# A change to a kernel

A Trainium2 kernel in raw Bass. Each change is traced through the code before it is run; then its result is given, and at the end why.

## The inputs

From the reference program:

~~~python
kernel_name = 'mk_flamingo_gated_d2_seqx_r4_0a4cf0'
~~~

The reference program's inputs, by name, type and shape:

~~~text
x: float32 [2, 1024, 256]
ctx_1024: float32 [2, 77, 256]
mask_BxS2_bf0: bool [2, 77]
g_xattn: float32 [2]
g_ffn: float32 [2]
L0_xattn_Wq: float32 [256, 256]
L0_xattn_bq: float32 [256]
L0_xattn_Wk: float32 [256, 256]
L0_xattn_bk: float32 [256]
L0_xattn_Wv: float32 [256, 256]
L0_xattn_bv: float32 [256]
L0_ffn_w_gate: float32 [768, 256]
L0_ffn_w_up: float32 [768, 256]
L0_ffn_w_down: float32 [256, 768]
L1_xattn_Wq: float32 [256, 256]
L1_xattn_bq: float32 [256]
L1_xattn_Wk: float32 [256, 256]
L1_xattn_bk: float32 [256]
L1_xattn_Wv: float32 [256, 256]
L1_xattn_bv: float32 [256]
L1_xattn_Wo: float32 [256, 256]
L1_xattn_bo: float32 [256]
L1_xattn_logit_scale: float32 [16]
L1_xattn_bias_table: float32 [257, 16]
L1_ffn_w_red: float32 [256, 16]
L1_ffn_wg: float32 [8, 16]
L1_ffn_W1: float32 [8, 256, 512]
L1_ffn_b1: float32 [8, 512]
L1_ffn_W2: float32 [8, 512, 256]
L1_ffn_b2: float32 [8, 256]
~~~

## The kernel

This version passes the check below. Parts that the changes do not touch are left out, as marked.

~~~python
import numpy as np
import concourse.bass as bass
from concourse import mybir
from contextlib import ExitStack
F32 = mybir.dt.float32
BF16 = mybir.dt.bfloat16
I16 = mybir.dt.int16
U16 = mybir.dt.uint16
I32 = mybir.dt.int32
U8 = mybir.dt.uint8
ALU = mybir.AluOpType
ACT = mybir.ActivationFunctionType
AX = mybir.AxisListType
ds = bass.ds
P = 128
NB, S, D = 2, 1024, 256
NT = NB * S // P
TB = S // P
KEYS = 77
CH = D // P
H, HD = 16, 16
HK = H * KEYS
HQ = 4
HQK = HQ * KEYS
NQ = H // HQ
VE = HD + 1
F = 768
FJ = F // P
BLK = 32
QB = 512
NQB = NB * S // QB
E, HID, G = 8, 512, 16
HJ = HID // P
NS = NT + E - 1
MAXD = 128
NEAR = 2
EXT = NEAR * P + KEYS - 1
ROW = D + 4
NMR, RSTD, COEF, IDC = D, D + 1, D + 2, D + 3
EPS = 1e-5
MAGIC = 1.5 * 2.0 ** 23
QMAX = 32767.0
TINY = 1e-12
NEG = -(2.0 ** 126)
NOWHERE = 1 << 20
class Signals:
    def __init__(self, sem):
# ... lines 48 to 60 left out
        self.consts = sem("consts")
# ... lines 62 to 142 left out
        self.mv_c = sem("mv_c")
        self.rstd_c = sem("rstd_c")
# ... lines 145 to 147 left out
        self.near_sb = sem("near_sb")
# ... lines 149 to 161 left out
        self.x3_done = sem("x3_done")
        self.mv_d = sem("mv_d")
        self.rstd_d = sem("rstd_d")
        self.y_d = sem("y_d")
        self.y4T_ps = sem("y4T_ps")
        self.y4T_sb = sem("y4T_sb")
        self.lg_ps = sem("lg_ps")
        self.lg_sb = sem("lg_sb")
        self.lx_sb = sem("lx_sb")
        self.ex_sb = sem("ex_sb")
        self.oh_sb = sem("oh_sb")
        self.cnt_ps = sem("cnt_ps")
        self.pos_sb = sem("pos_sb")
        self.scattered = sem("scattered")
        self.rows_in0 = sem("rows_in0")
        self.rows_in1 = sem("rows_in1")
        self.ys_sb = sem("ys_sb")
        self.ysT_ps = sem("ysT_ps")
        self.ysT_sb = sem("ysT_sb")
        self.h_ps = sem("h_ps")
        self.hb_sb = sem("hb_sb")
        self.gelu_sb = sem("gelu_sb")
        self.hT_ps = sem("hT_ps")
        self.hT_sb = sem("hT_sb")
        self.eo_ps = sem("eo_ps")
        self.res_sb = sem("res_sb")
        self.rows_out0 = sem("rows_out0")
        self.rows_out1 = sem("rows_out1")
        self.dve_step = sem("dve_step")
        self.act_step = sem("act_step")
        self.pool_step = sem("pool_step")
        self.dve_past = sem("dve_past")
        self.pool_past = sem("pool_past")
class Chain:
    def __init__(self, eng, sem):
        self.eng, self.sem, self.base, self.n = eng, sem, 0, 0
    def mark(self, ins):
        self.n += 1
        ins.then_inc(self.sem, 1)
        return self.base + self.n
    def link(self, ins):
        self.eng.wait_ge(self.sem, self.mark(ins))
    def enter(self, i, per):
        self.done, self.per = self.base + self.n, per
        self.base, self.n = self.done + i * per, 0
    def leave(self, times):
        assert self.n == self.per, (self.n, self.per)
        self.base, self.n = self.done + times * self.per, 0
def flamingo_kernel(nc, a, out):
    ctx = ExitStack()
    with ctx:
        def sb(name, shape, dt=F32):
            return ctx.enter_context(nc.sbuf_tensor(name, shape, dt))
        def sem(name):
            return ctx.enter_context(nc.semaphore(name))
        bank = [ctx.enter_context(nc.psum_tensor(f"bank{i}", [P, 512], F32)) for i in range(8)]
        pb = [b[:, :] for b in bank]
        rows_d = nc.dram_tensor("sorted_rows", [NS * P, ROW], F32).ap()
        ext_d = nc.dram_tensor("bias_by_distance", [H, EXT], F32).ap()
        X = sb("x_rows", [P, NT, ROW])
        XI = X[:, :, :].bitcast(I32)
        YT = sb("yT", [P, CH, NB * S])
        BIGG = sb("big_g", [P, FJ * NB * S])
        BIGU = sb("big_u", [P, FJ * NB * S])
        TMP = sb("tmp", [P, 6144])
        FW = sb("ffn_w", [P, 4608])
        GT = BIGG[:, :].rearrange("p (j n) -> p j n", j=FJ)
        UT_ = BIGU[:, :].rearrange("p (j n) -> p j n", j=FJ)
        def part(reg, off, shape, dt=F32):
            n = int(np.prod(shape[1:]))
            words = n if dt in (F32, I32) else n // 2
            v = reg[0:shape[0], off:off + words]
            if dt != F32:
                v = v.bitcast(dt)
            if len(shape) == 3:
                v = v.rearrange("p (a b) -> p a b", a=shape[1])
            if len(shape) == 4:
                v = v.rearrange("p (a b c) -> p a b c", a=shape[1], b=shape[2])
            return v
        ident = sb("ident", [P, P])
# ... lines 242 to 244 left out
        before = sb("before", [P, P], BF16)
        headof = sb("headof", [P, 8])
        expand = part(BIGU, 10880, [H, D])
        mhalf = sb("mhalf", [P, 4])
        half = sb("half", [E, 1])
        ids = sb("ids", [P, NT], I32)
        slot_i = part(BIGG, 4608, [P, NS, E - 1], I32)
        slot = sb("slot", [P, NS, E - 1])
        rank_i = part(BIGG, 4800, [P, E], I32)
# ... lines 254 to 256 left out
        CTX = part(BIGU, 8192, [KEYS, NB, D])
# ... lines 258 to 263 left out
        CTXT = part(BIGU, 8960, [P, CH, NB * KEYS])
# ... lines 265 to 274 left out
        stat = sb("stat", [P, 4, 6])
        mv = sb("mv", [P, 4, 2])
        ve = sb("ve", [P, 4])
        rstd = sb("rstd", [P, 4])
# ... lines 279 to 281 left out
        WN = part(BIGG, 0, [P, 18 * 8, BLK])
        WUT = part(FW, 0, [P, CH, F])
        WGT = part(FW, CH * F, [P, CH, F])
        WDT = part(FW, 2 * CH * F, [P, FJ, D])
# ... lines 286 to 294 left out
        HF = 3 * QB
# ... lines 296 to 316 left out
        KBD = sb("k_blockdiag", [P, NB * CH * 8, KEYS])
# ... lines 318 to 320 left out
        CM = sb("const_rows", [4, NB, HK], BF16)
# ... lines 322 to 326 left out
        BN = part(TMP, 1024, [P, NEAR * 3, HK], BF16)
# ... lines 328 to 335 left out
        WR = part(BIGU, 11136, [P, CH, G])
        WRT = part(BIGU, 11168, [G, D])
# ... lines 338 to 341 left out
        WGNT = sb("wgnT", [G, E])
        GM = sb("gm", [P, CH, E])
        W1 = part(BIGG, 0, [P, E * CH, HID])
        W2 = part(BIGU, 0, [P, E * HJ, D])
        B1 = part(FW, 0, [P, E * HID])
        B2 = part(TMP, 0, [P, E * D])
        y4 = part(BIGG, 8192, [P, 4, D])
        y4T = part(BIGG, 9216, [P, 4, D])
        LG = part(BIGU, 8192, [P, NT, E])
        LX = part(BIGU, 8320, [P, NT, E])
        LM = sb("lm", [P, NT])
        OH = part(BIGU, 8448, [P, NT, E])
        OHB = sb("onehotb", [P, NT, E], BF16)
        TOT = part(BIGU, 8576, [P, NT, E])
        CUM = part(BIGU, 8704, [P, NT + 1, E])
# ... lines 357 to 359 left out
        start128 = sb("start128", [P, E])
        pos_i = sb("pos_i", [P, NT], I32)
        rid = sb("row_ids", [P, 2], I32)
        eslot = sb("eslot", [P, NS])
        ob = part(BIGG, 8704, [P, 2, D])
        EXPS = sb("exp_of_slot", [P, NS], I32)
        YW = YT[:, :, :].rearrange("p a b -> p (a b)")
        rb = part(YW, 0, [P, 2, ROW])
        ys = part(YW, 520, [P, 2, D])
        ysT = part(YW, 1032, [P, 2, D])
        hb = part(YW, 1544, [P, 2, HID])
        hT = part(YW, 2568, [P, 2, HID])
        res = part(BIGG, 8192, [P, 2, D])
        pad = part(BIGG, 4864, [P, ROW])
        s = Signals(sem)
        block = ctx.enter_context(nc.Block())
        @block.sync
        def _(sp):
            def chunks(w):
                return w.rearrange("(c p) n -> p c n", p=P)
            def column(v):
                return v.rearrange("(c p) -> p c", p=P)
            def row(v):
                return v.rearrange("(a n) -> a n", a=1)
# ... lines 384 to 437 left out
            sp.dma_start(W2.rearrange("p (e c) h -> p e c h", e=E),
                         a["L1_ffn_W2"].rearrange("e (c p) h -> p e c h", p=P)).then_inc(s.ld_w2, 16)
            sp.dma_start(B1, row(a["L1_ffn_b1"].rearrange("e h -> (e h)")).to_broadcast([P, E * HID])).then_inc(s.ld_b1, 16)
            sp.wait_ge(s.x3_done, NT)
            sp.dma_start(B2, row(a["L1_ffn_b2"].rearrange("e h -> (e h)")).to_broadcast([P, E * D])).then_inc(s.ld_b2, 16)
            sp.wait_ge(s.scattered, 16 * NT)
            def rows_in(u, t, after):
                if after is not None:
                    sp.wait_ge(s.res_sb, after)
                sp.dma_start(rb[:, u, :], rows_d[ds(t * P, P), :]).then_inc(s.rows_in0 if u == 0 else s.rows_in1, 16)
            rows_in(0, 0, None)
            rows_in(1, 1, None)
            with sp.Fori(1, NS // 2) as i:
                rows_in(0, 2 * i, 2 * i - 1)
                rows_in(1, 2 * i + 1, 2 * i)
            rows_in(0, NS - 1, NS - 2)
        @block.gpsimd
        def _(pool):
            c = Chain(pool, s.pool_step)
# ... lines 457 to 462 left out
            c.link(pool.affine_select(out=flipb[:, :], in_=flipb[:, :], compare_op=ALU.not_equal, fill=1.0,
                                      base=-(P - 1), pattern=[[1, P]], channel_multiplier=1))
            pool.memset(half[:, :], 0.5)
            pool.memset(mhalf[:, :], -0.5).then_inc(s.consts, 1)
            c.link(pool.affine_select(out=headof[:, :], in_=ones[:, 0:8], compare_op=ALU.is_ge, fill=0.0,
                                      base=0, pattern=[[-HD, 8]], channel_multiplier=1))
            c.link(pool.affine_select(out=headof[:, :], in_=headof[:, :], compare_op=ALU.is_ge, fill=0.0,
# ... lines 470 to 485 left out
            def rstds(t, mv_ready, done, per):
                pool.wait_ge(mv_ready, t + 4)
                pool.sem_inc(s.pool_past, 1)
                c.link(pool.tensor_scalar(ve[:, :], mv[:, :, 1], EPS, None, ALU.add))
                pool.tensor_tensor(rstd[:, :], ve[:, :], mhalf[:, :], ALU.pow).then_inc(done, 1)
            with pool.Fori(0, NT // 4) as i:
                c.enter(i, 2)
                rstds(4 * i, s.mv_a, s.rstd_a, 2)
                rstds(4 * i, s.mv_b, s.rstd_b, 2)
            c.leave(NT // 4)
            pool.wait_ge(s.ld_l1, 16 * 14)
            pool.tensor_scalar(keep, keep8[:, :], -1.0, 1.0, ALU.mult, ALU.add).then_inc(s.keep_sb, 1)
            c.link(pool.tensor_scalar(mrow, mrow8[:, :], NEG, None, ALU.mult))
            mrow3 = mrow.rearrange("p (b k) -> p b k", b=NB)
# ... lines 500 to 523 left out
            def all_max(k, ready, done):
                pool.wait_ge(ready, 1)
                pool.partition_all_reduce(sc[:, k + 1:k + 2], sc[:, k:k + 1], P,
                                          bass.bass_isa.ReduceOp.max).then_inc(done, 1)
            all_max(0, s.ax_sb, s.ar_x)
            all_max(2, s.am_g, s.ar_g)
            all_max(4, s.am_z, s.ar_z)
            all_max(6, s.am_u, s.ar_u)
            all_max(8, s.am_p, s.ar_p)
            for n in range(NEAR):
                pool.wait_ge(s.ld_near, 16 * (n + 1))
                for k in range(3):
                    ins = pool.tensor_copy(BN[:, 3 * n + k, :], bstage)
                    if k < 2:
                        c.link(ins)
                        c.link(pool.tensor_tensor(bstage, bstage, BN[:, 3 * n + k, :], ALU.subtract))
                ins.then_inc(s.near_sb, 1)
            with pool.Fori(0, NT // 4) as i:
                c.enter(i, 1)
                rstds(4 * i, s.mv_c, s.rstd_c, 1)
            c.leave(NT // 4)
            with pool.Fori(0, NT // 4) as i:
                c.enter(i, 1)
                rstds(4 * i, s.mv_d, s.rstd_d, 1)
            c.leave(NT // 4)
            pool.wait_ge(s.pads_written, 16)
            pool.wait_ge(s.pos_sb, 1)
            for t in range(NT):
                pool.indirect_dma_start(rows_d, bass.IndirectOffsetOnAxis(pos_i[:, t:t + 1], 0),
                                        X[:, t, :], None).then_inc(s.scattered, 16)
            def rows_out(u, t):
                pool.wait_ge(s.res_sb, t + 1)
                pool.sem_inc(s.pool_past, 1)
                pool.indirect_dma_start(out.rearrange("b s d -> (b s) d"),
                                        bass.IndirectOffsetOnAxis(rid[:, u:u + 1], 0),
                                        res[:, u, :], None, bounds_check=NB * S - 1,
                                        oob_is_err=False).then_inc(s.rows_out0 if u == 0 else s.rows_out1, 16)
            with pool.Fori(0, NS // 2) as i:
                rows_out(0, 2 * i)
# ... lines 563 to 567 left out
        def _(act):
            c = Chain(act, s.act_step)
            def copy(out_, in_, ready, n, done, **k):
                act.wait_ge(ready, n)
                act.activation(out_, in_, ACT.Copy, **k).then_inc(done, 1)
            act.wait_ge(s.ld_l0, 16 * 9)
            act.activation(tg[:, :], gates[:, :], ACT.Tanh).then_inc(s.tg_sb, 1)
            act.wait_ge(s.tg_sb, 1)
            copy(CTXT, pb[0][:, 0:2 * NB * KEYS].rearrange("p (c n) -> p c n", c=CH), s.ctxT_ps, 1, s.ctxT_sb)
# ... lines 577 to 607 left out
            with act.Fori(0, NQB) as q:
                for j in range(FJ):
                    copy(GT[:, j, ds(q * QB, QB)], pb[j], s.gu_ps, FJ * q + j + 1, s.gu_sb)
            act.wait_ge(s.scal_g, 1)
            with act.Fori(0, NQB) as q:
                c.enter(q, 2)
                for h in range(2):
# ... lines 615 to 631 left out
            def ints(q):
                copy(UT_[:, :, ds(q * QB, QB)], GT[:, :, ds(q * QB, QB)], s.tq_p, q + 1, s.no_done, bias=-MAGIC)
# ... lines 634 to 644 left out
            def pair(t):
                for u in range(2):
                    for ci in range(CH):
                        act.wait_ge(s.q_ps, t + u + 1)
                        ins = act.activation(qT[:, u, ci * P:(ci + 1) * P], pb[u][:, ci * P:(ci + 1) * P], ACT.Identity,
                                             bias=bq1[:, ci:ci + 1])
                    ins.then_inc(s.q_sb, 1)
                for k in range(2 * NQ + 2):
                    if k < 2 * NQ:
                        e4 = e_[:, k // NQ, (k % NQ) * HQK:(k % NQ + 1) * HQK]
                        act.wait_ge(s.e_sub, NQ * t + k + 1)
                        act.activation(e4, e4, ACT.Exp).then_inc(s.e_exp, 1)
                    if k >= 2:
                        m = k - 2
                        copy(pT[:, m // NQ, (m % NQ) * 512:(m % NQ + 1) * 512], pb[6 + m % 2][0:KEYS, :],
                             s.pT_ps, NQ * t + m + 1, s.pT_sb)
                        if m == NQ + 1:
                            copy(attT[:, 0, :], pb[0][:, 0:D], s.attT_ps, t + 1, s.attT_sb)
                copy(attT[:, 1, :], pb[1][:, 0:D], s.attT_ps, t + 2, s.attT_sb)
            for b in range(NB):
                pair(b * TB)
                with act.Fori(0, (TB - NEAR) // 2) as i:
                    pair(b * TB + NEAR + 2 * i)
            with act.Fori(0, NT // 4) as i:
                for u in range(4):
                    copy(y4T[:, u, :], pb[u][:, 0:D], s.y4T_ps, 4 * i + u + 1, s.y4T_sb)
            act.wait_ge(s.lx_sb, 1)
            act.activation(LX, LX, ACT.Exp).then_inc(s.ex_sb, 1)
            def expert(u, t, rows):
                act.wait_ge(s.rows_in0 if u == 0 else s.rows_in1, rows)
                act.activation(ys[:, u, :], rb[:, u, 0:D], ACT.Identity, scale=rb[:, u, RSTD:RSTD + 1],
                               bias=rb[:, u, NMR:NMR + 1]).then_inc(s.ys_sb, 1)
            def transposed(u, t):
                copy(ysT[:, u, :], pb[u][:, 0:D], s.ysT_ps, t + 1, s.ysT_sb)
            def gelu(u, t):
                act.wait_ge(s.hb_sb, t + 1)
                act.activation(hb[:, u, :], hb[:, u, :], ACT.Gelu).then_inc(s.gelu_sb, 1)
            with act.Fori(0, NS // 2) as i:
                for u in range(2):
                    expert(u, 2 * i + u, 16 * (i + 1))
                for u in range(2):
                    transposed(u, 2 * i + u)
                for u in range(2):
                    gelu(u, 2 * i + u)
            expert(0, NS - 1, 16 * (NS // 2 + 1))
            transposed(0, NS - 1)
            gelu(0, NS - 1)
        @block.vector
        def _(dve):
            c = Chain(dve, s.dve_step)
            def stats(tiles, ready, after=None):
                if after is not None:
                    dve.wait_ge(*after)
                    dve.sem_inc(s.dve_past, 1)
                marks = [c.mark(dve.bn_stats(stat[:, u, :], x)) for u, x in enumerate(tiles)]
                dve.wait_ge(s.dve_step, marks[3])
                dve.sem_inc(s.dve_past, 1)
                for u in range(4):
                    dve.bn_aggr(mv[:, u, :], stat[:, u, :]).then_inc(ready, 1)
            def normalise(u, y, x):
                return dve.tensor_scalar(y, x, mv[:, u, 0:1], rstd[:, u:u + 1], ALU.subtract, ALU.mult)
            def rows(t):
                return X[:, ds(t, 1), 0:D].rearrange("p a d -> p (a d)")
# ... lines 708 to 745 left out
            def scalar(k, in_, op0, s1, op1=None, s2=None):
                c.link(dve.tensor_scalar(sc[:, k:k + 1], in_, s1, s2, op0, op1 if op1 is not None else ALU.bypass))
# ... lines 748 to 849 left out
            with dve.Fori(0, NT // 4) as i:
# ... lines 851 to 856 left out
                stats([rows(t + u) for u in range(4)], s.mv_c, (s.dve_step, mk))
                dve.wait_ge(s.rstd_c, i + 1)
                for u in range(4):
                    dve.wait_ge(s.y3T_ps, t + u + 1)
                    normalise(u, y3[:, u, :], rows(t + u)).then_inc(s.y_c, 1)
            c.leave(NT // 4)
            def pair(t, i, per):
                c.enter(i, per)
                def head_out(u):
                    dve.wait_ge(s.o_ps, t + u + 1)
                    o = pb[u][:, 0:H * VE].rearrange("p (h d) -> p h d", d=VE)
                    c.link(dve.reciprocal(rd[:, u, :], o[:, :, HD]))
                    dve.tensor_tensor(att[:, u, :].rearrange("p (h d) -> p h d", d=HD), o[:, :, 0:HD],
                                      rd[:, u, :].unsqueeze(2).to_broadcast([P, H, HD]), ALU.mult).then_inc(s.att_sb, 1)
                def residual(u):
                    dve.wait_ge(s.wo_ps, t + u + 1)
                    dve.tensor_tensor(rows(t + u), pb[u][:, 0:D], rows(t + u), ALU.add).then_inc(s.x3_done, 1)
                for k in range(2 * NQ):
                    u, hq = k // NQ, k % NQ
                    if k == NQ + 3:
                        head_out(0)
                    s4 = pb[2 + k % 4][:, 0:HQK].rearrange("p (h k) -> p h k", h=HQ)
                    m4 = mx[:, k % 2, :]
                    dve.wait_ge(s.s_ps, NQ * t + k + 1)
                    c.link(dve.tensor_reduce(m4, s4, AX.X, ALU.max))
                    dve.tensor_tensor(e_[:, u, hq * HQK:(hq + 1) * HQK].rearrange("p (h k) -> p h k", h=HQ), s4,
                                      m4.unsqueeze(2).to_broadcast([P, HQ, KEYS]), ALU.subtract).then_inc(s.e_sub, 1)
                residual(0)
                head_out(1)
                residual(1)
            per = 2 * NQ + 2
            for b in range(NB):
                pair(b * TB, 0, per)
                c.leave(1)
                with dve.Fori(0, (TB - NEAR) // 2) as i:
                    pair(b * TB + NEAR + 2 * i, i, per)
                c.leave((TB - NEAR) // 2)
            with dve.Fori(0, NT // 4) as i:
                c.enter(i, 8)
                t = 4 * i
                stats([rows(t + u) for u in range(4)], s.mv_d, (s.x3_done, t + 4))
                dve.wait_ge(s.rstd_d, i + 1)
                for u in range(4):
                    normalise(u, y4[:, u, :], rows(t + u)).then_inc(s.y_d, 1)
                dve.tensor_copy(X[:, ds(t, 4), RSTD], rstd[:, :])
                dve.scalar_tensor_tensor(X[:, ds(t, 4), NMR], mv[:, :, 0], -1.0, rstd[:, :], ALU.mult, ALU.mult)
                for u in range(4):
                    dve.wait_ge(s.lg_ps, t + u + 1)
                    c.mark(dve.tensor_copy(LG[:, ds(t + u, 1), :].rearrange("p a e -> p (a e)"), pb[4 + u][:, 0:E]))
            c.leave(NT // 4)
            dve.wait_ge(s.dve_step, c.base)
            c.link(dve.tensor_reduce(LM[:, :], LG, AX.X, ALU.max))
            LMB = LM[:, :].unsqueeze(2).to_broadcast([P, NT, E])
            dve.tensor_tensor(LX, LG, LMB, ALU.subtract).then_inc(s.lx_sb, 1)
            c.link(dve.tensor_tensor(OH, LG, LMB, ALU.is_ge))
            c.link(dve.tensor_tensor(OH, OH, rank[:, :].unsqueeze(1).to_broadcast([P, NT, E]), ALU.mult))
# ... lines 913 to 940 left out
            c.link(dve.tensor_reduce(eslot[:, :], slot[:, :, :], AX.X, ALU.add))
            dve.tensor_copy(EXPS[:, :], eslot[:, :]).then_inc(s.slots_sb, 1)
            dve.wait_ge(s.slots_sb, 1)
            dve.wait_ge(s.ld_b1, 16)
            dve.wait_ge(s.ld_b2, 16)
            def bias1(u, t, e):
                dve.wait_ge(s.h_ps, t + 1)
                dve.tensor_tensor(hb[:, u, :], pb[2 + u], B1[:, ds(e * HID, HID)], ALU.add).then_inc(s.hb_sb, 1)
            def hidden(u, t):
                dve.wait_ge(s.hT_ps, t + 1)
                dve.tensor_copy(hT[:, u, :], pb[4 + u]).then_inc(s.hT_sb, 1)
            def result(u, t, e):
                dve.wait_ge(s.eo_ps, t + 1)
                dve.tensor_copy(rid[:, u:u + 1], rb[:, u, IDC:IDC + 1].bitcast(I32))
                c.link(dve.tensor_tensor(ob[:, u, :], pb[6 + u][:, 0:D], B2[:, ds(e * D, D)], ALU.add))
                dve.scalar_tensor_tensor(res[:, u, :], ob[:, u, :], rb[:, u, COEF:COEF + 1], rb[:, u, 0:D],
                                         ALU.mult, ALU.add).then_inc(s.res_sb, 1)
            def experts(us, t, waits):
                es = [dve.value_load(EXPS[0:1, ds(t + u, 1)], min_val=0, max_val=E - 1) for u in us]
                for u in us:
                    bias1(u, t + u, es[u])
                for u in us:
                    hidden(u, t + u)
                for u in us:
                    if waits is not None:
                        dve.wait_ge(s.rows_out0 if u == 0 else s.rows_out1, waits)
                    result(u, t + u, es[u])
            c.enter(0, 2)
            experts((0, 1), 0, None)
            c.leave(1)
            with dve.Fori(1, NS // 2) as i:
                c.enter(i - 1, 2)
                experts((0, 1), 2 * i, 16 * i)
            c.leave(NS // 2 - 1)
            c.enter(0, 1)
            experts((0,), NS - 1, 16 * (NS // 2))
            c.leave(1)
        @block.tensor
        def _(pe):
            def mm(out_, lhsT, rhs, first, last):
                return pe.matmul(out_, lhsT=lhsT, rhs=rhs, start=first, stop=last)
            pe.wait_ge(s.consts, 1)
            pe.wait_ge(s.ld_l0, 16 * 9)
            for ci in range(CH):
# ... lines 985 to 1019 left out
            def transposed(ps, y, done):
                for ci in range(CH):
                    ins = pe.transpose(ps[:, ci * P:(ci + 1) * P], y[:, ci * P:(ci + 1) * P], ident[:, :])
                ins.then_inc(done, 1)
# ... lines 1024 to 1067 left out
            WF = BIGG[:, 0:4608]
# ... lines 1069 to 1096 left out
            def y3_in(q):
                for u in range(4):
                    pe.wait_ge(s.y_c, 4 * q + u + 1)
                    if q:
                        pe.wait_ge(s.y3T_sb, 4 * q + u - 3)
                    transposed(pb[4 + u], y3[:, u, :], s.y3T_ps)
# ... lines 1103 to 1106 left out
                if q:
                    y3_in(q - 1)
            y3_in(NQB - 1)
            def pair(b, t, near):
                for u in range(2):
                    pe.wait_ge(s.y3T_sb, NT)
                    for dj in range(CH):
                        for ci in range(CH):
                            ins = mm(pb[u][:, dj * P:(dj + 1) * P], WQ1[:, ci, dj * P:(dj + 1) * P],
                                     YT[:, ci, ds((t + u) * P, P)], ci == 0, ci == CH - 1)
                    ins.then_inc(s.q_ps, 1)
                def scores(k):
                    u, hq = k // NQ, k % NQ
                    ps = pb[2 + k % 4][:, 0:HQK]
                    cols = slice(hq * HQK, (hq + 1) * HQK)
                    ci, n = hq // 2, (b * CH + hq // 2) * 8 + (hq % 2) * HQ
                    mm(ps, qT[:, u, ci * P:(ci + 1) * P], KBD[:, n:n + HQ, :].rearrange("p h k -> p (h k)"), True, False)
                    if near:
                        for m in range(3):
                            mm(ps, flipb[:, :], BN[:, 3 * u + m, cols], False, False)
                    ins = mm(ps, onesb[0:1 if near else 4, :], CM[0:1 if near else 4, b, cols], False, True)
                    ins.then_inc(s.s_ps, 1)
# ... lines 1129 to 1142 left out
                def project_in(u):
                    pe.wait_ge(s.att_sb, t + u + 1)
                    transposed(pb[u], att[:, u, :], s.attT_ps)
# ... lines 1146 to 1164 left out
                project(1)
                pe.wait_ge(s.x3_done, t + 2)
            pe.wait_ge(s.kbd_sb, 1)
            pe.wait_ge(s.wo_sb, 1)
            pe.wait_ge(s.ld_const, 16 * 7)
            pe.wait_ge(s.near_sb, NEAR)
            for b in range(NB):
                pair(b, b * TB, True)
                with pe.Fori(0, (TB - NEAR) // 2) as i:
                    pair(b, b * TB + NEAR + 2 * i, False)
            with pe.Fori(0, NT // 4) as i:
                for u in range(4):
                    pe.wait_ge(s.y_d, 4 * i + u + 1)
                    transposed(pb[u], y4[:, u, :], s.y4T_ps)
                for u in range(4):
                    pe.wait_ge(s.y4T_sb, 4 * i + u + 1)
                    for ci in range(CH):
                        ins = mm(pb[4 + u][:, 0:E], y4T[:, u, ci * P:(ci + 1) * P], GM[:, ci, :], ci == 0, ci == CH - 1)
                    ins.then_inc(s.lg_ps, 1)
            pe.wait_ge(s.oh_sb, 1)
            oh = OHB[:, :, :].rearrange("p t e -> p (t e)")
            mm(pb[0][:, 0:NT * E], before[:, :], oh, True, True)
            mm(pb[1][:, 0:NT * E], onesb[:, :], oh, True, True).then_inc(s.cnt_ps, 1)
            pe.wait_ge(s.pos_sb, 1)
            pe.wait_ge(s.slots_sb, 1)
            pe.wait_ge(s.ld_w1, 16)
            pe.wait_ge(s.ld_w2, 16)
            def experts(us, t):
                es = [pe.value_load(EXPS[0:1, ds(t + u, 1)], min_val=0, max_val=E - 1) for u in us]
                W1f = W1.rearrange("p n h -> p (n h)")
                W2f = W2.rearrange("p n h -> p (n h)")
                for u in us:
                    pe.wait_ge(s.ys_sb, t + u + 1)
                    transposed(pb[u], ys[:, u, :], s.ysT_ps)
                for u in us:
                    pe.wait_ge(s.ysT_sb, t + u + 1)
                    for ci in range(CH):
                        ins = mm(pb[2 + u], ysT[:, u, ci * P:(ci + 1) * P], W1f[:, ds(es[u] * (CH * HID) + ci * HID, HID)],
                                 ci == 0, ci == CH - 1)
                    ins.then_inc(s.h_ps, 1)
                for u in us:
                    pe.wait_ge(s.gelu_sb, t + u + 1)
                    for j in range(HJ):
                        ins = pe.transpose(pb[4 + u][:, j * P:(j + 1) * P], hb[:, u, j * P:(j + 1) * P], ident[:, :])
                    ins.then_inc(s.hT_ps, 1)
                for u in us:
                    pe.wait_ge(s.hT_sb, t + u + 1)
                    for j in range(HJ):
                        ins = mm(pb[6 + u][:, 0:D], hT[:, u, j * P:(j + 1) * P], W2f[:, ds(es[u] * (HJ * D) + j * D, D)],
                                 j == 0, j == HJ - 1)
                    ins.then_inc(s.eo_ps, 1)
                pe.wait_ge(s.res_sb, t + len(us))
            with pe.Fori(0, NS // 2) as i:
                experts((0, 1), 2 * i)
            experts((0,), NS - 1)
_INS = ["x", "ctx_1024", "mask_BxS2_bf0", "g_xattn", "g_ffn",
        "L0_xattn_Wq", "L0_xattn_bq", "L0_xattn_Wk", "L0_xattn_bk", "L0_xattn_Wv", "L0_xattn_bv",
        "L0_ffn_w_gate", "L0_ffn_w_up", "L0_ffn_w_down",
# ... lines 1223 to 1225 left out
def kernel(**inputs):
# ... lines 1227 to 1230 left out
    for name in _INS:
        v = np.ascontiguousarray(inputs[name])
        arrays[f"in_{name}"] = v
        args[name] = nc.dram_tensor(f"in_{name}", v.shape, mybir.dt.from_np(v.dtype), kind="ExternalInput").ap()
    out = nc.dram_tensor("out_0", (NB, S, D), F32, kind="ExternalOutput").ap()
# ... lines 1236 to 1239 left out
~~~

## The check

Each version is built for the chip and then run in the instruction-level simulator with its race detector on. The run must end, and the outputs must be finite and agree with the reference within bounds. A version can fail by a data race, a semaphore race, a deadlock, NaN or inf, wrong values, a read of memory that it has not written, or a refusal by the build. The simulator fills memory that was never written with NaN and refuses most reads of bytes that still belong to an earlier tile.

## Change 1, to the kernel above

~~~diff
--- before.py
+++ after.py
@@ -32,6 +32,7 @@
 E, HID, G = 8, 512, 16
 HJ = HID // P
 NS = NT + E - 1
+NP = NS // 2
 MAXD = 128
 NEAR = 2
 EXT = NEAR * P + KEYS - 1
@@ -166,15 +167,13 @@
         self.y4T_ps = sem("y4T_ps")
         self.y4T_sb = sem("y4T_sb")
         self.lg_ps = sem("lg_ps")
-        self.lg_sb = sem("lg_sb")
         self.lx_sb = sem("lx_sb")
         self.ex_sb = sem("ex_sb")
         self.oh_sb = sem("oh_sb")
         self.cnt_ps = sem("cnt_ps")
         self.pos_sb = sem("pos_sb")
         self.scattered = sem("scattered")
-        self.rows_in0 = sem("rows_in0")
-        self.rows_in1 = sem("rows_in1")
+        self.rows_in = sem("rows_in")
         self.ys_sb = sem("ys_sb")
         self.ysT_ps = sem("ysT_ps")
         self.ysT_sb = sem("ysT_sb")
@@ -245,8 +244,9 @@
         before = sb("before", [P, P], BF16)
         headof = sb("headof", [P, 8])
         expand = part(BIGU, 10880, [H, D])
-        mhalf = sb("mhalf", [P, 4])
+        mhalf = sb("mhalf", [P, NT])
         half = sb("half", [E, 1])
+        warm = sb("warm", [1, 1])
         ids = sb("ids", [P, NT], I32)
         slot_i = part(BIGG, 4608, [P, NS, E - 1], I32)
         slot = sb("slot", [P, NS, E - 1])
@@ -360,16 +360,19 @@
         start128 = sb("start128", [P, E])
         pos_i = sb("pos_i", [P, NT], I32)
         rid = sb("row_ids", [P, 2], I32)
+        mv4 = sb("mv4", [P, NT, 2])
+        ve4 = sb("ve4", [P, NT])
+        rstd4 = sb("rstd4", [P, NT])
         eslot = sb("eslot", [P, NS])
-        ob = part(BIGG, 8704, [P, 2, D])
         EXPS = sb("exp_of_slot", [P, NS], I32)
         YW = YT[:, :, :].rearrange("p a b -> p (a b)")
-        rb = part(YW, 0, [P, 2, ROW])
-        ys = part(YW, 520, [P, 2, D])
-        ysT = part(YW, 1032, [P, 2, D])
-        hb = part(YW, 1544, [P, 2, HID])
-        hT = part(YW, 2568, [P, 2, HID])
-        res = part(BIGG, 8192, [P, 2, D])
+        rb = [part(BIGG, 8192, [P, NP + 1, ROW]), part(BIGU, 8192, [P, NP, ROW])]
+        ys = part(YW, 0, [P, 2, D])
+        ysT = part(YW, 512, [P, 2, D])
+        hb = part(YW, 1024, [P, 2, HID])
+        hT = part(YW, 2048, [P, 2, HID])
+        res = part(YW, 3072, [P, 2, D])
+        ob = part(YW, 3584, [P, 2, D])
         pad = part(BIGG, 4864, [P, ROW])
         s = Signals(sem)
         block = ctx.enter_context(nc.Block())
@@ -441,16 +444,11 @@
             sp.wait_ge(s.x3_done, NT)
             sp.dma_start(B2, row(a["L1_ffn_b2"].rearrange("e h -> (e h)")).to_broadcast([P, E * D])).then_inc(s.ld_b2, 16)
             sp.wait_ge(s.scattered, 16 * NT)
-            def rows_in(u, t, after):
-                if after is not None:
-                    sp.wait_ge(s.res_sb, after)
-                sp.dma_start(rb[:, u, :], rows_d[ds(t * P, P), :]).then_inc(s.rows_in0 if u == 0 else s.rows_in1, 16)
-            rows_in(0, 0, None)
-            rows_in(1, 1, None)
-            with sp.Fori(1, NS // 2) as i:
-                rows_in(0, 2 * i, 2 * i - 1)
-                rows_in(1, 2 * i + 1, 2 * i)
-            rows_in(0, NS - 1, NS - 2)
+            rows_t = rows_d.rearrange("(t p) c -> p t c", p=P)
+            for u in range(2):
+                sp.dma_start(rb[u][:, 0, :], rows_t[:, u, :]).then_inc(s.rows_in, 16)
+            for u in range(2):
+                sp.dma_start(rb[u][:, 1:, :], rows_t[:, 2 + u::2, :]).then_inc(s.rows_in, 16)
         @block.gpsimd
         def _(pool):
             c = Chain(pool, s.pool_step)
@@ -463,6 +461,7 @@
             c.link(pool.affine_select(out=flipb[:, :], in_=flipb[:, :], compare_op=ALU.not_equal, fill=1.0,
                                       base=-(P - 1), pattern=[[1, P]], channel_multiplier=1))
             pool.memset(half[:, :], 0.5)
+            pool.memset(warm[:, :], 0.0)
             pool.memset(mhalf[:, :], -0.5).then_inc(s.consts, 1)
             c.link(pool.affine_select(out=headof[:, :], in_=ones[:, 0:8], compare_op=ALU.is_ge, fill=0.0,
                                       base=0, pattern=[[-HD, 8]], channel_multiplier=1))
@@ -487,7 +486,7 @@
                 pool.wait_ge(mv_ready, t + 4)
                 pool.sem_inc(s.pool_past, 1)
                 c.link(pool.tensor_scalar(ve[:, :], mv[:, :, 1], EPS, None, ALU.add))
-                pool.tensor_tensor(rstd[:, :], ve[:, :], mhalf[:, :], ALU.pow).then_inc(done, 1)
+                pool.tensor_tensor(rstd[:, :], ve[:, :], mhalf[:, 0:4], ALU.pow).then_inc(done, 1)
             with pool.Fori(0, NT // 4) as i:
                 c.enter(i, 2)
                 rstds(4 * i, s.mv_a, s.rstd_a, 2)
@@ -530,6 +529,10 @@
             all_max(4, s.am_z, s.ar_z)
             all_max(6, s.am_u, s.ar_u)
             all_max(8, s.am_p, s.ar_p)
+            with pool.Fori(0, NT // 4) as i:
+                c.enter(i, 1)
+                rstds(4 * i, s.mv_c, s.rstd_c, 1)
+            c.leave(NT // 4)
             for n in range(NEAR):
                 pool.wait_ge(s.ld_near, 16 * (n + 1))
                 for k in range(3):
@@ -538,21 +541,16 @@
                         c.link(ins)
                         c.link(pool.tensor_tensor(bstage, bstage, BN[:, 3 * n + k, :], ALU.subtract))
                 ins.then_inc(s.near_sb, 1)
-            with pool.Fori(0, NT // 4) as i:
-                c.enter(i, 1)
-                rstds(4 * i, s.mv_c, s.rstd_c, 1)
-            c.leave(NT // 4)
-            with pool.Fori(0, NT // 4) as i:
-                c.enter(i, 1)
-                rstds(4 * i, s.mv_d, s.rstd_d, 1)
-            c.leave(NT // 4)
+            pool.wait_ge(s.mv_d, NT)
+            c.link(pool.tensor_scalar(ve4[:, :], mv4[:, :, 1], EPS, None, ALU.add))
+            pool.tensor_tensor(rstd4[:, :], ve4[:, :], mhalf[:, :], ALU.pow).then_inc(s.rstd_d, 1)
             pool.wait_ge(s.pads_written, 16)
             pool.wait_ge(s.pos_sb, 1)
             for t in range(NT):
                 pool.indirect_dma_start(rows_d, bass.IndirectOffsetOnAxis(pos_i[:, t:t + 1], 0),
                                         X[:, t, :], None).then_inc(s.scattered, 16)
             def rows_out(u, t):
-                pool.wait_ge(s.res_sb, t + 1)
+                pool.wait_ge(s.res_sb, 2 + t + 1)
                 pool.sem_inc(s.pool_past, 1)
                 pool.indirect_dma_start(out.rearrange("b s d -> (b s) d"),
                                         bass.IndirectOffsetOnAxis(rid[:, u:u + 1], 0),
@@ -570,6 +568,7 @@
             def copy(out_, in_, ready, n, done, **k):
                 act.wait_ge(ready, n)
                 act.activation(out_, in_, ACT.Copy, **k).then_inc(done, 1)
+            act.wait_ge(s.consts, 1)
             act.wait_ge(s.ld_l0, 16 * 9)
             act.activation(tg[:, :], gates[:, :], ACT.Tanh).then_inc(s.tg_sb, 1)
             act.wait_ge(s.tg_sb, 1)
@@ -608,6 +607,7 @@
             with act.Fori(0, NQB) as q:
                 for j in range(FJ):
                     copy(GT[:, j, ds(q * QB, QB)], pb[j], s.gu_ps, FJ * q + j + 1, s.gu_sb)
+            act.activation(warm[:, :], warm[:, :], ACT.Sigmoid)
             act.wait_ge(s.scal_g, 1)
             with act.Fori(0, NQB) as q:
                 c.enter(q, 2)
@@ -662,33 +662,45 @@
                             copy(attT[:, 0, :], pb[0][:, 0:D], s.attT_ps, t + 1, s.attT_sb)
                 copy(attT[:, 1, :], pb[1][:, 0:D], s.attT_ps, t + 2, s.attT_sb)
             for b in range(NB):
-                pair(b * TB)
                 with act.Fori(0, (TB - NEAR) // 2) as i:
-                    pair(b * TB + NEAR + 2 * i)
+                    pair(b * TB + 2 * i)
+                pair(b * TB + TB - NEAR)
             with act.Fori(0, NT // 4) as i:
                 for u in range(4):
-                    copy(y4T[:, u, :], pb[u][:, 0:D], s.y4T_ps, 4 * i + u + 1, s.y4T_sb)
+                    copy(y4T[:, u, :], pb[u][:, 0:D], s.y4T_ps, 4 + 4 * i + u + 1, s.y4T_sb)
             act.wait_ge(s.lx_sb, 1)
             act.activation(LX, LX, ACT.Exp).then_inc(s.ex_sb, 1)
-            def expert(u, t, rows):
-                act.wait_ge(s.rows_in0 if u == 0 else s.rows_in1, rows)
-                act.activation(ys[:, u, :], rb[:, u, 0:D], ACT.Identity, scale=rb[:, u, RSTD:RSTD + 1],
-                               bias=rb[:, u, NMR:NMR + 1]).then_inc(s.ys_sb, 1)
-            def transposed(u, t):
-                copy(ysT[:, u, :], pb[u][:, 0:D], s.ysT_ps, t + 1, s.ysT_sb)
-            def gelu(u, t):
-                act.wait_ge(s.hb_sb, t + 1)
+            def normalised(u, i):
+                row = rb[u][:, ds(i, 1), :].rearrange("p a c -> p (a c)")
+                act.activation(ys[:, u, :], row[:, 0:D], ACT.Identity, scale=row[:, RSTD:RSTD + 1],
+                               bias=row[:, NMR:NMR + 1]).then_inc(s.ys_sb, 1)
+            def transposed(u, i):
+                copy(ysT[:, u, :], pb[u][:, 0:D], s.ysT_ps, 2 * i + u + 1, s.ysT_sb)
+            def gelu(u, i):
+                act.wait_ge(s.hb_sb, 2 * i + u + 1)
                 act.activation(hb[:, u, :], hb[:, u, :], ACT.Gelu).then_inc(s.gelu_sb, 1)
-            with act.Fori(0, NS // 2) as i:
-                for u in range(2):
-                    expert(u, 2 * i + u, 16 * (i + 1))
-                for u in range(2):
-                    transposed(u, 2 * i + u)
-                for u in range(2):
-                    gelu(u, 2 * i + u)
-            expert(0, NS - 1, 16 * (NS // 2 + 1))
-            transposed(0, NS - 1)
-            gelu(0, NS - 1)
+            act.activation(warm[:, :], warm[:, :], ACT.Gelu)
+            act.wait_ge(s.rows_in, 16 * 2)
+            for u in range(2):
+                normalised(u, 0)
+            for u in range(2):
+                transposed(u, 0)
+            act.wait_ge(s.rows_in, 16 * 4)
+            for u in range(2):
+                normalised(u, 1)
+            def step(i, now, nxt, nxt2):
+                gelu(0, i)
+                for u in nxt:
+                    transposed(u, i + 1)
+                if len(now) > 1:
+                    gelu(1, i)
+                for u in nxt2:
+                    normalised(u, i + 2)
+            with act.Fori(0, NP - 2) as i:
+                step(i, (0, 1), (0, 1), (0, 1))
+            step(NP - 2, (0, 1), (0, 1), (0,))
+            step(NP - 1, (0, 1), (0,), ())
+            step(NP, (0,), (), ())
         @block.vector
         def _(dve):
             c = Chain(dve, s.dve_step)
@@ -860,7 +872,7 @@
                     dve.wait_ge(s.y3T_ps, t + u + 1)
                     normalise(u, y3[:, u, :], rows(t + u)).then_inc(s.y_c, 1)
             c.leave(NT // 4)
-            def pair(t, i, per):
+            def pair(t, tile, i, per):
                 c.enter(i, per)
                 def head_out(u):
                     dve.wait_ge(s.o_ps, t + u + 1)
@@ -870,7 +882,7 @@
                                       rd[:, u, :].unsqueeze(2).to_broadcast([P, H, HD]), ALU.mult).then_inc(s.att_sb, 1)
                 def residual(u):
                     dve.wait_ge(s.wo_ps, t + u + 1)
-                    dve.tensor_tensor(rows(t + u), pb[u][:, 0:D], rows(t + u), ALU.add).then_inc(s.x3_done, 1)
+                    dve.tensor_tensor(rows(tile + u), pb[u][:, 0:D], rows(tile + u), ALU.add).then_inc(s.x3_done, 1)
                 for k in range(2 * NQ):
                     u, hq = k // NQ, k % NQ
                     if k == NQ + 3:
@@ -884,26 +896,38 @@
                 residual(0)
                 head_out(1)
                 residual(1)
-            per = 2 * NQ + 2
+                dve.wait_ge(s.x3_done, t + 2)
+                dve.sem_inc(s.dve_past, 1)
+                for u in range(2):
+                    mk = c.mark(dve.bn_stats(stat[:, u, :], rows(tile + u)))
+                dve.wait_ge(s.dve_step, mk)
+                dve.sem_inc(s.dve_past, 1)
+                for u in range(2):
+                    mk = c.mark(dve.bn_aggr(mv[:, u, :], stat[:, u, :]))
+                dve.wait_ge(s.dve_step, mk)
+                dve.tensor_copy(mv4[:, ds(tile, 2), :], mv[:, 0:2, :]).then_inc(s.mv_d, 2)
+            per = 2 * NQ + 6
             for b in range(NB):
-                pair(b * TB, 0, per)
+                with dve.Fori(0, (TB - NEAR) // 2) as i:
+                    pair(b * TB + 2 * i, b * TB + NEAR + 2 * i, i, per)
+                c.leave((TB - NEAR) // 2)
+                pair(b * TB + TB - NEAR, b * TB, 0, per)
                 c.leave(1)
-                with dve.Fori(0, (TB - NEAR) // 2) as i:
-                    pair(b * TB + NEAR + 2 * i, i, per)
-                c.leave((TB - NEAR) // 2)
+            dve.sem_inc(s.y4T_ps, 4)
+            dve.wait_ge(s.rstd_d, 1)
             with dve.Fori(0, NT // 4) as i:
-                c.enter(i, 8)
-                t = 4 * i
-                stats([rows(t + u) for u in range(4)], s.mv_d, (s.x3_done, t + 4))
-                dve.wait_ge(s.rstd_d, i + 1)
-                for u in range(4):
-                    normalise(u, y4[:, u, :], rows(t + u)).then_inc(s.y_d, 1)
-                dve.tensor_copy(X[:, ds(t, 4), RSTD], rstd[:, :])
-                dve.scalar_tensor_tensor(X[:, ds(t, 4), NMR], mv[:, :, 0], -1.0, rstd[:, :], ALU.mult, ALU.mult)
-                for u in range(4):
-                    dve.wait_ge(s.lg_ps, t + u + 1)
-                    c.mark(dve.tensor_copy(LG[:, ds(t + u, 1), :].rearrange("p a e -> p (a e)"), pb[4 + u][:, 0:E]))
+                c.enter(i, 1)
+                for u in range(4):
+                    t = 4 * i + u
+                    dve.wait_ge(s.y4T_ps, t + 1)
+                    dve.tensor_scalar(y4[:, u, :], rows(t), mv4[:, ds(t, 1), 0], rstd4[:, ds(t, 1)],
+                                      ALU.subtract, ALU.mult).then_inc(s.y_d, 1)
+                dve.wait_ge(s.lg_ps, i + 1)
+                c.mark(dve.tensor_copy(LG[:, ds(4 * i, 4), :],
+                                       pb[4][:, 0:4 * E].rearrange("p (t e) -> p t e", e=E)))
             c.leave(NT // 4)
+            dve.tensor_copy(X[:, :, RSTD], rstd4[:, :])
+            dve.scalar_tensor_tensor(X[:, :, NMR], mv4[:, :, 0], -1.0, rstd4[:, :], ALU.mult, ALU.mult)
             dve.wait_ge(s.dve_step, c.base)
             c.link(dve.tensor_reduce(LM[:, :], LG, AX.X, ALU.max))
             LMB = LM[:, :].unsqueeze(2).to_broadcast([P, NT, E])
@@ -943,37 +967,43 @@
             dve.wait_ge(s.slots_sb, 1)
             dve.wait_ge(s.ld_b1, 16)
             dve.wait_ge(s.ld_b2, 16)
-            def bias1(u, t, e):
-                dve.wait_ge(s.h_ps, t + 1)
+            def bias1(u, i):
+                e = dve.value_load(EXPS[0:1, ds(2 * i + u, 1)], min_val=0, max_val=E - 1)
+                dve.wait_ge(s.h_ps, 2 * i + u + 1)
                 dve.tensor_tensor(hb[:, u, :], pb[2 + u], B1[:, ds(e * HID, HID)], ALU.add).then_inc(s.hb_sb, 1)
-            def hidden(u, t):
-                dve.wait_ge(s.hT_ps, t + 1)
+            def hidden(u, i):
+                dve.wait_ge(s.hT_ps, 2 * i + u + 1)
                 dve.tensor_copy(hT[:, u, :], pb[4 + u]).then_inc(s.hT_sb, 1)
-            def result(u, t, e):
-                dve.wait_ge(s.eo_ps, t + 1)
-                dve.tensor_copy(rid[:, u:u + 1], rb[:, u, IDC:IDC + 1].bitcast(I32))
+            def result(u, i, first=False):
+                row = rb[u][:, ds(i, 1), :].rearrange("p a c -> p (a c)")
+                e = dve.value_load(EXPS[0:1, ds(2 * i + u, 1)], min_val=0, max_val=E - 1)
+                if not first:
+                    dve.wait_ge(s.rows_out0 if u == 0 else s.rows_out1, 16 * i)
+                dve.tensor_copy(rid[:, u:u + 1], row[:, IDC:IDC + 1].bitcast(I32))
+                dve.wait_ge(s.eo_ps, 2 * i + u + 1)
                 c.link(dve.tensor_tensor(ob[:, u, :], pb[6 + u][:, 0:D], B2[:, ds(e * D, D)], ALU.add))
-                dve.scalar_tensor_tensor(res[:, u, :], ob[:, u, :], rb[:, u, COEF:COEF + 1], rb[:, u, 0:D],
+                dve.scalar_tensor_tensor(res[:, u, :], ob[:, u, :], row[:, COEF:COEF + 1], row[:, 0:D],
                                          ALU.mult, ALU.add).then_inc(s.res_sb, 1)
-            def experts(us, t, waits):
-                es = [dve.value_load(EXPS[0:1, ds(t + u, 1)], min_val=0, max_val=E - 1) for u in us]
-                for u in us:
-                    bias1(u, t + u, es[u])
-                for u in us:
-                    hidden(u, t + u)
-                for u in us:
-                    if waits is not None:
-                        dve.wait_ge(s.rows_out0 if u == 0 else s.rows_out1, waits)
-                    result(u, t + u, es[u])
+            def step(i, now, prev, first=False):
+                for u in now:
+                    bias1(u, i)
+                for u in prev:
+                    result(u, i - 1, first)
+                for u in now:
+                    hidden(u, i)
+            dve.sem_inc(s.res_sb, 2)
+            dve.wait_ge(s.rows_in, 16 * 4)
+            step(0, (0, 1), ())
             c.enter(0, 2)
-            experts((0, 1), 0, None)
+            step(1, (0, 1), (0, 1), True)
             c.leave(1)
-            with dve.Fori(1, NS // 2) as i:
-                c.enter(i - 1, 2)
-                experts((0, 1), 2 * i, 16 * i)
-            c.leave(NS // 2 - 1)
-            c.enter(0, 1)
-            experts((0,), NS - 1, 16 * (NS // 2))
+            with dve.Fori(2, NP) as i:
+                c.enter(i - 2, 2)
+                step(i, (0, 1), (0, 1))
+            c.leave(NP - 2)
+            c.enter(0, 3)
+            step(NP, (0,), (0, 1))
+            step(NP + 1, (), (0,))
             c.leave(1)
         @block.tensor
         def _(pe):
@@ -1107,13 +1137,13 @@
                 if q:
                     y3_in(q - 1)
             y3_in(NQB - 1)
-            def pair(b, t, near):
+            def pair(b, t, tile, near):
                 for u in range(2):
                     pe.wait_ge(s.y3T_sb, NT)
                     for dj in range(CH):
                         for ci in range(CH):
                             ins = mm(pb[u][:, dj * P:(dj + 1) * P], WQ1[:, ci, dj * P:(dj + 1) * P],
-                                     YT[:, ci, ds((t + u) * P, P)], ci == 0, ci == CH - 1)
+                                     YT[:, ci, ds((tile + u) * P, P)], ci == 0, ci == CH - 1)
                     ins.then_inc(s.q_ps, 1)
                 def scores(k):
                     u, hq = k // NQ, k % NQ
@@ -1167,11 +1197,11 @@
             pe.wait_ge(s.kbd_sb, 1)
             pe.wait_ge(s.wo_sb, 1)
             pe.wait_ge(s.ld_const, 16 * 7)
-            pe.wait_ge(s.near_sb, NEAR)
             for b in range(NB):
-                pair(b, b * TB, True)
                 with pe.Fori(0, (TB - NEAR) // 2) as i:
-                    pair(b, b * TB + NEAR + 2 * i, False)
+                    pair(b, b * TB + 2 * i, b * TB + NEAR + 2 * i, False)
+                pe.wait_ge(s.near_sb, NEAR)
+                pair(b, b * TB + TB - NEAR, b * TB, True)
             with pe.Fori(0, NT // 4) as i:
                 for u in range(4):
                     pe.wait_ge(s.y_d, 4 * i + u + 1)
@@ -1179,8 +1209,9 @@
                 for u in range(4):
                     pe.wait_ge(s.y4T_sb, 4 * i + u + 1)
                     for ci in range(CH):
-                        ins = mm(pb[4 + u][:, 0:E], y4T[:, u, ci * P:(ci + 1) * P], GM[:, ci, :], ci == 0, ci == CH - 1)
-                    ins.then_inc(s.lg_ps, 1)
+                        ins = mm(pb[4][:, u * E:(u + 1) * E], y4T[:, u, ci * P:(ci + 1) * P], GM[:, ci, :],
+                                 ci == 0, ci == CH - 1)
+                ins.then_inc(s.lg_ps, 1)
             pe.wait_ge(s.oh_sb, 1)
             oh = OHB[:, :, :].rearrange("p t e -> p (t e)")
             mm(pb[0][:, 0:NT * E], before[:, :], oh, True, True)
@@ -1189,34 +1220,48 @@
             pe.wait_ge(s.slots_sb, 1)
             pe.wait_ge(s.ld_w1, 16)
             pe.wait_ge(s.ld_w2, 16)
-            def experts(us, t):
-                es = [pe.value_load(EXPS[0:1, ds(t + u, 1)], min_val=0, max_val=E - 1) for u in us]
-                W1f = W1.rearrange("p n h -> p (n h)")
-                W2f = W2.rearrange("p n h -> p (n h)")
-                for u in us:
-                    pe.wait_ge(s.ys_sb, t + u + 1)
-                    transposed(pb[u], ys[:, u, :], s.ysT_ps)
-                for u in us:
-                    pe.wait_ge(s.ysT_sb, t + u + 1)
-                    for ci in range(CH):
-                        ins = mm(pb[2 + u], ysT[:, u, ci * P:(ci + 1) * P], W1f[:, ds(es[u] * (CH * HID) + ci * HID, HID)],
-                                 ci == 0, ci == CH - 1)
-                    ins.then_inc(s.h_ps, 1)
-                for u in us:
-                    pe.wait_ge(s.gelu_sb, t + u + 1)
-                    for j in range(HJ):
-                        ins = pe.transpose(pb[4 + u][:, j * P:(j + 1) * P], hb[:, u, j * P:(j + 1) * P], ident[:, :])
-                    ins.then_inc(s.hT_ps, 1)
-                for u in us:
-                    pe.wait_ge(s.hT_sb, t + u + 1)
-                    for j in range(HJ):
-                        ins = mm(pb[6 + u][:, 0:D], hT[:, u, j * P:(j + 1) * P], W2f[:, ds(es[u] * (HJ * D) + j * D, D)],
-                                 j == 0, j == HJ - 1)
-                    ins.then_inc(s.eo_ps, 1)
-                pe.wait_ge(s.res_sb, t + len(us))
-            with pe.Fori(0, NS // 2) as i:
-                experts((0, 1), 2 * i)
-            experts((0,), NS - 1)
+            W1f = W1.rearrange("p n h -> p (n h)")
+            W2f = W2.rearrange("p n h -> p (n h)")
+            def inputs(u, i):
+                pe.wait_ge(s.ys_sb, 2 * i + u + 1)
+                transposed(pb[u], ys[:, u, :], s.ysT_ps)
+            def layer1(u, i):
+                e = pe.value_load(EXPS[0:1, ds(2 * i + u, 1)], min_val=0, max_val=E - 1)
+                pe.wait_ge(s.ysT_sb, 2 * i + u + 1)
+                for ci in range(CH):
+                    ins = mm(pb[2 + u], ysT[:, u, ci * P:(ci + 1) * P], W1f[:, ds(e * (CH * HID) + ci * HID, HID)],
+                             ci == 0, ci == CH - 1)
+                ins.then_inc(s.h_ps, 1)
+            def hiddenT(u, i):
+                pe.wait_ge(s.gelu_sb, 2 * i + u + 1)
+                for j in range(HJ):
+                    ins = pe.transpose(pb[4 + u][:, j * P:(j + 1) * P], hb[:, u, j * P:(j + 1) * P], ident[:, :])
+                ins.then_inc(s.hT_ps, 1)
+            def layer2(u, i):
+                e = pe.value_load(EXPS[0:1, ds(2 * i + u, 1)], min_val=0, max_val=E - 1)
+                pe.wait_ge(s.res_sb, 2 * i + u + 1)
+                pe.wait_ge(s.hT_sb, 2 * i + u + 1)
+                for j in range(HJ):
+                    ins = mm(pb[6 + u][:, 0:D], hT[:, u, j * P:(j + 1) * P], W2f[:, ds(e * (HJ * D) + j * D, D)],
+                             j == 0, j == HJ - 1)
+                ins.then_inc(s.eo_ps, 1)
+            def step(i, now, nxt, prev):
+                for u in now:
+                    layer1(u, i)
+                for u in nxt:
+                    inputs(u, i + 1)
+                for u in prev:
+                    layer2(u, i - 1)
+                for u in now:
+                    hiddenT(u, i)
+            for u in range(2):
+                inputs(u, 0)
+            step(0, (0, 1), (0, 1), ())
+            with pe.Fori(1, NP - 1) as i:
+                step(i, (0, 1), (0, 1), (0, 1))
+            step(NP - 1, (0, 1), (0,), (0, 1))
+            step(NP, (0,), (), (0, 1))
+            step(NP + 1, (), (), (0,))
 _INS = ["x", "ctx_1024", "mask_BxS2_bf0", "g_xattn", "g_ffn",
         "L0_xattn_Wq", "L0_xattn_bq", "L0_xattn_Wk", "L0_xattn_bk", "L0_xattn_Wv", "L0_xattn_bv",
         "L0_ffn_w_gate", "L0_ffn_w_up", "L0_ffn_w_down",
~~~

### Trace

1. Hunks in order.
- `NP = NS // 2`.
- Signals: `lg_sb` goes, and `rows_in0`/`rows_in1` become one `rows_in`.
- Buffers: `mhalf` widened; `warm`, `mv4`, `ve4`, `rstd4` added. `rb` moves to BIGG/BIGU at 8192. `ys`, `ysT`, `hb`, `hT`, `res`, `ob` are packed into YT.
- SP: four unthrottled row loads, all incrementing `rows_in`.
- Pool: memset of `warm`; `rstd_c` work before the near copies; one `rstd_d` computation; `rows_out` threshold +2.
- ACT: `consts` wait, two warm activations, pair order, `y4T_ps` offset 4, pipelined expert steps.
- DVE: pair order with `tile`, stats inside the pair, `mv_d` by 2, one LG copy per four tiles, pipelined experts, `res_sb` preset to 2.
- PE: pair order, later `near_sb` wait, router outputs all in `pb[4]`, pipelined experts.

2. Constants: NT=16, TB=8, NS=23, NP=11. `rb[0]` takes 12*260=3120 words, 8192..11312 of the 12288 in BIGG. `rb[1]` takes 2860 words, 8192..11052 of BIGU. W1 and W2 end at 8192. In YT, `res` is 3072..3584 and `ob` 3584..4096, of 4096. All fit. Slice `2 + u::2` of 23 gives 11 tiles (2..22) for u=0, matching `rb[0][:, 1:]`, and 10 tiles (3..21) for u=1. Shapes agree.

3. Are the new `rb` bytes free? They cover, among others, `y4`, `y4T`, LG, LX, OH, TOT, CUM. SP loads after `scattered >= 256`, the scatters follow `pos_sb`, and the printed router work precedes that. Whether lines 913 to 940 read CUM after `pos_sb` is left out; no fault can be rested on it.

4. Attention order. For b=0 the counters t=0,2,4 take tiles 2,4,6, then t=6 takes tile 0; b=1 takes 10,12,14 and then 8. PE uses the same tiles in YT, and the near pair comes last after `near_sb`. Each DVE pair marks 8 reductions, 2 reciprocals, 2 `bn_stats` and 2 `bn_aggr`: 14 = `2 * NQ + 6`. The last `wait_ge(s.x3_done, t + 2)` needs 16, which `residual(1)` gives. Statistics are waited on through `mk` before aggregation and before the copy to `mv4`.

5. `mv_d` receives 2 per pair over eight pairs: 16 = NT, and Pool waits for 16. The Trainium skill's overview says compute semaphores increment by 1, so `.then_inc(s.mv_d, 2)` leaves a question of legality. That statement names no refusal for an increment of 2, so this remains a small build risk, not a finding.

6. Router. DVE presets `y4T_ps` to 4, so t=0..3 pass; t=4 needs 5, PE's first transpose, which frees `y4[:, 0]`. PE's increments depend on `y_d`, issued after the preset. ACT waits for 5 first and 20 last, matching the offset. `pb[4]` holds four disjoint column groups completed one after another, so a later start flag clears bits only of finished groups. PE's next group needs `y_d` of trip i+1, which DVE produces after copying `pb[4]`. The chain count is 1 per trip. `mv4[:, ds(t, 1), 0]` and `rstd4[:, ds(t, 1)]` are both [P,1] fp32, legal scalars.

7. Does `warm` have a writer before its reads? Pool's memset precedes the `consts` increment, and ACT waits on `consts`. Sigmoid of 0 and then Gelu of 0.5 are finite.

8. Expert pipeline, first trips. PE does inputs 0, layer1 0, inputs 1, hiddenT 0; then layer1 1, inputs 2, layer2 0, hiddenT 1. ACT supplies normalised 0 and 1 before gelu 0, transposed 1 after gelu(0,0), and normalised 2 at the end of its step 0. PE's `ys_sb` needs of 3,4 and then 5,6 are thus met with no cycle. `ysT[0]` is rewritten after `hb_sb` 1, implying layer1(0,0) finished; `ysT[1]` after `ysT_ps` 4, behind layer1(1,0) in PE order. The skill's tensor engine page states that matmuls complete in program order.

9. Reuse on a middle trip, i=5. `pb[2+u]` is rewritten after hiddenT(u,4) waited on gelu; `pb[4+u]` after layer2(u,4) waited on `hT_sb`; `hT` after result(u,4) waited on `eo_ps`; `pb[6+u]` by layer2(u,5) after `res_sb` 11+u, which is 2 + 9 + u results, including result(u,4). `res` and `rid` in result(u,5) wait for `rows_out` 80, five completed outputs. Pool's `2 + t + 1` matches the preset.

10. Last trips: ACT's loop covers 0..8, then step 9 normalises (0,11), step 10 transposes it, step 11 does its gelu. PE finishes with layer1(0,11), layer2(0,10), layer2(1,10), hiddenT(0,11), layer2(0,11). DVE's tail has three results and `c.enter(0, 3)`. No deadlock appears.

11. Does `rows_in` identify which load landed? SP runs, with no wait between them, `rb[u][:, 0, :]` for u=0,1 and then `rb[u][:, 1:, :]` for u=0,1, each `.then_inc(s.rows_in, 16)`. The total is 64. ACT then has `act.wait_ge(s.rows_in, 16 * 2)` and reads `rb[0][:, 0]` and `rb[1][:, 0]`. All four can be in flight when that wait is evaluated. Each 128-partition HWDGE load runs on 16 engines, each posting its own +1.

12. Can 32 be reached without both small loads? Suppose load A gives 16, load B gives 15, and one engine finishes its shares of load C and adds 1: the value is 32 while one engine's part of B is missing. The skill's DMA page says exactly that two DMAs in flight sharing a semaphore can pass a wait through the later one's early completions, and that completion is not FIFO per issuing engine. Large C makes this less likely in time but orders nothing. Nothing else gates `normalised(1, 0)`. The replaced code used `rows_in0` and `rows_in1`, each reload gated by `res_sb`, so each threshold there had one meaning.

13. The other thresholds of `rows_in` are 64 in ACT and DVE, the full total, so they are unambiguous. `scattered` is waited at its full total too. Only the 32 threshold is partial with later increments unordered against it.

14. Weighing: the partial wait at 32 can be met by different sets of increments on every schedule as the code stands, and a detector that examines ordering meets it at ACT's first expert read. The consequent unordered read of `rb` is the same fault seen as a data race, ranked second. The increment of 2 on `mv_d` is a lesser build risk. The forecast is a semaphore race on `rows_in`.

Verdict before the run: it fails with a semaphore race (chance of passing: 10 in 100).

### Result

The version failed with a semaphore race.

~~~text
SemaphoreRace: Activation (I-1059) waits for semaphore $227 rows_in >= 32, which can be met by SP (I-105) (incremented it to 16), SP (I-106) (incremented it to 32) and also by SP (I-107) (incremented it to 48), SP (I-108) (incremented it to 64): on hardware the wait may pass after either.
~~~

## Trying a fix

Steps 11 and 12 found this: Activation (I-1059) waits for `rows_in` >= 32, while SP (I-107) and (I-108) raise the same semaphore unordered. The two bulk loads need their own semaphore, so that 32 is each pair's full total; the 64 waits in ACT and DVE must follow.

~~~diff
--- before.py
+++ after.py
@@ -175,4 +175,5 @@
         self.scattered = sem("scattered")
         self.rows_in = sem("rows_in")
+        self.rows_rest = sem("rows_rest")
         self.ys_sb = sem("ys_sb")
         self.ysT_ps = sem("ysT_ps")
@@ -449,5 +450,5 @@
                 sp.dma_start(rb[u][:, 0, :], rows_t[:, u, :]).then_inc(s.rows_in, 16)
             for u in range(2):
-                sp.dma_start(rb[u][:, 1:, :], rows_t[:, 2 + u::2, :]).then_inc(s.rows_in, 16)
+                sp.dma_start(rb[u][:, 1:, :], rows_t[:, 2 + u::2, :]).then_inc(s.rows_rest, 16)
         @block.gpsimd
         def _(pool):
@@ -686,5 +687,5 @@
             for u in range(2):
                 transposed(u, 0)
-            act.wait_ge(s.rows_in, 16 * 4)
+            act.wait_ge(s.rows_rest, 16 * 2)
             for u in range(2):
                 normalised(u, 1)
@@ -993,5 +994,6 @@
                     hidden(u, i)
             dve.sem_inc(s.res_sb, 2)
-            dve.wait_ge(s.rows_in, 16 * 4)
+            dve.wait_ge(s.rows_in, 16 * 2)
+            dve.wait_ge(s.rows_rest, 16 * 2)
             step(0, (0, 1), ())
             c.enter(0, 2)
~~~

Each of the two semaphores now gets 16 from two loads, and every wait asks for all 32, so no uncounted increment remains. ACT has passed the first wait before the second, and DVE takes both before reading `rb`. Change 1 removed three semaphores and added one, so one more stays within the old number. The remaining risk is a fault that the stop at (I-1059) hid, above all left-out router reads of BIGU words that `rb[1]` now covers. Chance of passing: 85 in 100.

The patched version passed the check.

The run confirms that no wait on the row loads can now be met early in the check; the patched version was not run on a chip. It cures the fault and keeps all four loads in flight together, giving up no overlap that change 1 set out to gain. DVE still waits for all four loads, as it did at 64. The forecast's worry over router reads of BIGU was a guess at left-out lines, and the check reports no fault there.

## Why change 1 failed

The deciding rule is on the Trainium skill's DMA page: a semaphore counts up to 16 independently finishing engines per DMA, so two DMAs in flight on one semaphore can satisfy a threshold before the earlier one has landed. On a chip `normalised` could read stale words of `rb[0]` or `rb[1]`. Before the change each slot had its own semaphore, and each reload was gated by `res_sb`.

The trace in hindsight. The forecast was right. Steps 11 and 12 decided it, and step 13 correctly cleared the waits at 64. The result settles step 5's doubt: the failing version got past the build to the simulator, and the patched version keeps `.then_inc(s.mv_d, 2)`, so the build accepts it. Step 3 left open whether left-out lines read CUM late; the patched version keeps that `rb` placement and passes, so the check finds no fault there. The data race ranked second is not reported; it would be the same missing order, and the repair removes it.

To carry over. When a change merges per-slot DMA semaphores or drops the waits between loads, list every DMA that can be in flight on each semaphore. A wait below their combined total does not show which load has landed, unless every increment that it leaves out is ordered after the wait or after the increments that it counts.
